# A change to a kernel

A Trainium2 kernel in raw Bass. Each change is traced through the code before it is run; then its result is given, and at the end why.

## The inputs

From the reference program:

~~~python
kernel_name = 'mk_conv_seq_d2_conv_nchw256_r2_7018dc'
~~~

The reference program's inputs, by name, type and shape:

~~~text
x: float32 [4, 128, 32, 32]
L0_conv_W_in1: float32 [512, 128]
L0_conv_conv_w1: float32 [256, 4]
L0_conv_conv_b1: float32 [256]
L0_conv_W_x1: float32 [40, 256]
L0_conv_W_dt1: float32 [256, 8]
L0_conv_b_dt1: float32 [256]
L0_conv_A_log1: float32 [256, 16]
L0_conv_D_skip1: float32 [256]
L0_conv_W_out1: float32 [128, 256]
L0_conv_W_in2: float32 [512, 128]
L0_conv_conv_w2: float32 [256, 4]
L0_conv_conv_b2: float32 [256]
L0_conv_W_x2: float32 [40, 256]
L0_conv_W_dt2: float32 [256, 8]
L0_conv_b_dt2: float32 [256]
L0_conv_A_log2: float32 [256, 16]
L0_conv_D_skip2: float32 [256]
L0_conv_W_out2: float32 [128, 256]
L1_conv_gamma0: float32 [128]
L1_conv_beta0: float32 [128]
L1_conv_w0: float32 [128, 128, 3, 3]
L1_conv_gamma1: float32 [128]
L1_conv_beta1: float32 [128]
L1_conv_w1: float32 [128, 128, 3, 3]
~~~

## The kernel

This version passes the check below. Parts that the changes do not touch are left out, as marked.

~~~python
from contextlib import ExitStack
import concourse.bass as bass
from concourse import mybir
ALU = mybir.AluOpType
ACT = mybir.ActivationFunctionType
AX = mybir.AxisListType
F32 = mybir.dt.float32
BF16 = mybir.dt.bfloat16
NB, C, H, W = 4, 128, 32, 32
HW = H * W
D = C
L = W
E_IN = 2 * D
HALVES = E_IN // 128
NST = 16
RANK = D // 16
VECTORS = 3
KCONV = 4
TOKENS = NB * HW
CHUNK = 512
CSEQ = CHUNK // L
BLOCKS = CHUNK // 128
MAMBAS = 2
CHUNKS_PER_IMAGE = HW // CHUNK
ITEMS_PER_IMAGE = CHUNKS_PER_IMAGE * MAMBAS
ITEMS = NB * ITEMS_PER_IMAGE
LAST = ITEMS * NST
BC = 2 * NST
PARTS = 3
LPAD = KCONV - 1
TAPS = 9
EPS = 1e-5
HP, WP = H + 2, W + 2
TILES = NB * 2
ROWS = H // 2
WCOUNT = C * C * TAPS
SLOTS = 8
PAIRS = 2
PRODUCTS = 2
FAR = 1e33
A_LEAST = 1e-30
TURNED = (2, 5, 8, 11, 14)
PLAIN = tuple(s for s in range(NST) if s not in TURNED)
POOL_C = (2, 3, 5, 8, 9, 11, 14, 15)
DVE_C = tuple(s for s in range(NST) if s not in POOL_C)
B_GROUPS = ((0, 1), (3, 4), (6, 7), (9, 10), (12, 13), (15,))
C_GROUPS = tuple((s, s + 1) for s in range(0, NST, 2))
PE_TAPS = {14: ((2, 0), (2, 1)), 15: ((2, 2), (2, 3)), 0: ((1, 4), (1, 5)), 1: ((1, 6),), 2: ((1, 7),)}
PE_OUT = {10: (0,), 11: (1, 2), 12: (3,)}
POOL_B = {0: (4,), 2: (6,), 3: (7,), 5: (9,), 6: (10,), 8: (12,), 9: (13,), 11: (15,), 13: (16,), 14: (17,), 15: (19,)}
AT_POST = 3
SUM_LAG = 3
AT_SILU = 3
AT_Z = 4
AT_DBC = 5
AT_DT = 6
AT_EXP = 7
AT_LOST = 8
AT_LN = 9
AT_ADD = 10
AT_U = 11
AT_B_TOK = 11
AT_TURN = (13, 14)
AT_OUT = 13
AT_KERNELS = (11, 12, 13)
AT_STATS = 8
def before(states, n):
    return n // NST * len(states) + sum(s < n % NST for s in states)
def mamba_conv_kernel(nc, t, out):
    x = t["x"]
    ctx = ExitStack()
    with ctx:
        def sb(name, shape, dt=F32):
            return ctx.enter_context(nc.sbuf_tensor(name, shape, dt))
        def sem(name):
            return ctx.enter_context(nc.semaphore(name))
        ident = sb("ident", [128, 128])
        ident2 = sb("ident2", [128, 64])
        d_diag = [sb(f"d_diag{m}", [128, HALVES, 64]) for m in range(2)]
        eps = sb("eps", [128, 1])
        state = sb("state", [128, SLOTS, HALVES, CHUNK])
        raw = state[:, :, :, :].rearrange("p a h n -> p (a h n)")
        raw_used = [0]
        def staged(columns):
            raw_used[0] += columns
            assert raw_used[0] <= SLOTS * HALVES * CHUNK
            return raw[:, raw_used[0] - columns:raw_used[0]]
        XROWS = BC + RANK
        w_in_raw = [staged(4 * 128).rearrange("p (a d) -> p a d", a=4) for m in range(2)]
        w_x_raw = [staged(E_IN)[0:XROWS, :] for m in range(2)]
        w_dt_raw = [staged(HALVES * XROWS).rearrange("p (a r) -> p a r", a=HALVES) for m in range(2)]
        w_out_raw = [staged(E_IN) for m in range(2)]
        vectors_raw = [staged(128)[0:VECTORS * HALVES, :] for m in range(2)]
        w_tap_raw = [staged(HALVES * KCONV * 128).rearrange("p (h k d) -> p h k d", h=HALVES, k=KCONV)
                     for m in range(2)]
        w_tap = [sb(f"w_tap{m}", [128, HALVES, KCONV, 128]) for m in range(2)]
        w_z = [sb(f"w_z{m}", [128, HALVES, 128]) for m in range(2)]
        w_x = [sb(f"w_x{m}", [128, HALVES, XROWS]) for m in range(2)]
        w_dt = [sb(f"w_dt{m}", [XROWS, E_IN]) for m in range(2)]
        w_out = [sb(f"w_out{m}", [128, HALVES, 128]) for m in range(2)]
        conv_w = [sb(f"conv_w{m}", [128, HALVES, KCONV]) for m in range(2)]
        vectors = [sb(f"vectors{m}", [128, VECTORS * HALVES]) for m in range(2)]
        conv_b, b_dt, d_skip = ([vectors[m][:, HALVES * v:HALVES * v + HALVES] for m in range(2)]
                                for v in range(VECTORS))
        a_neg = [sb(f"a_neg{m}", [128, HALVES, NST]) for m in range(2)]
        k_t = [sb(f"k_t{n}", [128, TAPS, 128], BF16) for n in range(2)]
        k_abs = sb("k_abs", [128, 2])
        k_mean = sb("k_mean", [128, 2])
        k_mean_sq = sb("k_mean_sq", [128, 2])
        gamma = [sb(f"gamma{n}", [128, 1]) for n in range(2)]
        beta = [sb(f"beta{n}", [128, 1]) for n in range(2)]
        x_tok = sb("x_tok", [128, TOKENS // 128, 128])
        k_room = sb("k_room", [128, TOKENS // 128, 128])
        y_gated = [r[:, :, :].rearrange("p a d -> p (a d)").rearrange("p (g n) -> p g n", g=4)
                   for r in (x_tok, k_room)]
        tok = k_room[:, :, :].rearrange("p a d -> p (a d)")
        k_raw = [tok[:, n * C * TAPS:(n + 1) * C * TAPS] for n in range(2)]
        k_sign = [tok[:, (4 + n) * C * TAPS // 2:(5 + n) * C * TAPS // 2].bitcast(BF16) for n in range(2)]
        ones = tok[:, 3 * C * TAPS:3 * C * TAPS + 128]
        ident16 = tok[:, 3 * C * TAPS + 128:3 * C * TAPS + 192].bitcast(BF16)
        x_t = sb("x_t", [128, TOKENS // L, LPAD + L])
        x_flat = x_t[:, :, :].rearrange("p q l -> p (q l)")
        X_IMAGE = (HW // L) * (LPAD + L)
        res = [x_flat[:, b * X_IMAGE:b * X_IMAGE + HW] for b in range(NB)]
        xc = [sb(f"xc{m}", [128, HALVES, CHUNK]) for m in range(2)]
        gate = [sb(f"gate{m}", [128, HALVES, CHUNK]) for m in range(2)]
        dt = [sb(f"dt{m}", [128, HALVES, CHUNK]) for m in range(2)]
        u = sb("u", [128, HALVES, CHUNK])
        u_tok = sb("u_tok", [128, BLOCKS, E_IN])
        b_tok = [sb(f"b_tok{m}", [128, BLOCKS, NST]) for m in range(2)]
        product = [sb(f"product{j}", [128, BLOCKS, E_IN]) for j in range(PRODUCTS)]
        dbc = sb("dbc", [XROWS, CHUNK])
        sp_e = sb("sp_e", [128, HALVES, CHUNK])
        sp_l = sb("sp_l", [128, HALVES, CHUNK])
        b_wide = sb("b_wide", [128, len(PLAIN), CHUNK])
        c_wide = sb("c_wide", [128, NST, CHUNK])
        c_flat = c_wide[:, :, :].rearrange("p s n -> p (s n)")
        PAD_WORDS = NB * HP * WP // 2
        pad = [c_flat[:, p * PAD_WORDS:(p + 1) * PAD_WORDS].bitcast(BF16).rearrange(
            "p (b h w) -> p b h w", b=NB, h=HP) for p in range(PARTS)]
        act_f, act_r = sp_e, sp_l
        bc_rows = [nc.dram_tensor(f"bc_rows{j}", [BC, CHUNK], F32, kind="Internal").ap() for j in range(2)]
        stats = sb("stats", [128, TILES, 6])
        mv = sb("mv", [128, 2])
        bn_tmp = sb("bn_tmp", [128, 4])
        bn_ab = sb("bn_ab", [128, 4])
        bn_a = [bn_ab[:, n:n + 1] for n in range(2)]
        bn_b = [bn_ab[:, 2 + n:3 + n] for n in range(2)]
        banks = ctx.enter_context(nc.psum_tensor("bank", [128, 8, CHUNK], F32))
        bank = [banks[:, i, :] for i in range(8)]
        pair = [banks[:, HALVES * j:HALVES * j + HALVES, :] for j in range(PAIRS)]
        y_sum = banks[:, 4:6, :]
        work = [bank[6], bank[7]]
        works = banks[:, 6:8, :]
        load_w = [sem(f"load_w{m}") for m in range(2)]
        load_x = sem("load_x")
        load_res = [sem(f"load_res{b}") for b in range(NB)]
        load_k = sem("load_k")
        consts = sem("consts")
        zeros = sem("zeros")
        pads_zero = sem("pads_zero")
        identities = sem("identities")
        twin_ready = sem("twin_ready")
        a_exp = sem("a_exp")
        a_ready = sem("a_ready")
        taps_ready = sem("taps_ready")
        k_signed = sem("k_signed")
        k_mm = sem("k_mm")
        k_copied = sem("k_copied")
        k_summed = sem("k_summed")
        k_mean_ready = sem("k_mean_ready")
        setup_mm = sem("setup_mm")
        setup_act = sem("setup_act")
# ... lines 174 to 207 left out
        diag_ready = sem("diag_ready")
        gated = sem("gated")
        out_mm = sem("out_mm")
        res_added = sem("res_added")
# ... lines 212 to 225 left out
        def wait(eng, semaphore, count):
            if count > 0:
                eng.wait_ge(semaphore, count)
        def wait_output(eng, n):
            if n % NST in POOL_C:
                wait(eng, output_pool, before(POOL_C, n + 1))
            else:
                wait(eng, output_dve, before(DVE_C, n + 1))
        def wait_pair_free(eng, n):
            last = n - PAIRS
            if last < 0:
                return
            if last % NST in POOL_C:
                wait(eng, scanned, last + 1)
            else:
                wait(eng, output_dve, before(DVE_C, last + 1))
        def wait_slot_free(eng, n):
            wait(eng, summed, n - SLOTS + 1)
        def image_output(k):
            half = k % ITEMS_PER_IMAGE
            return half if k >= ITEMS_PER_IMAGE and half < 2 else None
        def outputs_before(k):
            return 2 * (k // ITEMS_PER_IMAGE - 1) + k % ITEMS_PER_IMAGE
        def inner(part, n):
            b, r = n // 2, ROWS * (n % 2)
            return pad[part][:, b, 1 + r:1 + r + ROWS, 1:1 + W]
        def tile(n):
            return state[:, n % SLOTS, :, :]
        def flat(halves):
            return halves.rearrange("p h n -> p (h n)")
        def over_halves(row):
            return row.unsqueeze(1).to_broadcast([128, HALVES, CHUNK])
        def res_half(n):
            return res[n // 2][:, n % 2 * CHUNK:(n % 2 + 1) * CHUNK]
        def load_x_tokens(eng, first, last):
            rows = x.rearrange("b c h w -> (b c h w)").rearrange("(a p d) -> p a d", p=128, d=D)
            a, b = first * CHUNK // 128, last * CHUNK // 128
            eng.dma_start(x_tok[:, a:b, :], rows[:, a:b, :]).then_inc(load_x, 16)
        def load_matrices(eng, m):
            s, w = str(m + 1), t[f"L0_conv_W_x{m + 1}"]
            eng.dma_start(w_in_raw[m][:, :, :],
                          t[f"L0_conv_W_in{s}"].rearrange("(a p) d -> p a d", p=128)).then_inc(load_w[m], 16)
            eng.dma_start(w_x_raw[m][0:BC, :], w[RANK:RANK + BC, :]).then_inc(load_w[m], 16)
            eng.dma_start(w_x_raw[m][BC:XROWS, :], w[0:RANK, :]).then_inc(load_w[m], 16)
            rows = t[f"L0_conv_W_out{s}"].rearrange("c (h i q) -> c i h q", h=HALVES, i=2)
            for i in range(2):
                eng.dma_start(w_out_raw[m][:, 128 * i:128 * i + 128].rearrange("c (h q) -> c h q", h=HALVES),
                              rows[:, i, :, :]).then_inc(load_w[m], 16)
        def load_vectors(eng, m):
            s = str(m + 1)
            eng.dma_start(conv_w[m][:, :, :],
                          t[f"L0_conv_conv_w{s}"].rearrange("(a p) k -> p a k", p=128)).then_inc(load_w[m], 16)
            eng.dma_start(a_neg[m][:, :, :],
                          t[f"L0_conv_A_log{s}"].rearrange("(a p) n -> p a n", p=128)).then_inc(load_w[m], 16)
            for v, name in enumerate(("conv_b", "b_dt", "D_skip")):
                eng.dma_start(vectors_raw[m][HALVES * v:HALVES * v + HALVES, :],
                              t[f"L0_conv_{name}{s}"].rearrange("(a p) -> a p", p=128)).then_inc(load_w[m], 16)
            eng.wait_ge(zeros, m + 1)
            eng.dma_start(w_dt_raw[m][:, :, BC:],
                          t[f"L0_conv_W_dt{s}"].rearrange("(a p) r -> p a r", p=128)).then_inc(load_w[m], 16)
        W_LOADS = 16 * (1 + 2 + 2 + 1 + 1 + VECTORS + 1)
        K_LOADS = 16 * 2 * 3
        def weight_groups(m):
            for h in range(HALVES):
                yield ("w", m, [w_tap_raw[m][:, h, k, :] for k in range(KCONV)], 128, (0, 128),
                       w_tap[m][:, h, :, :].rearrange("p k e -> p (k e)"))
            yield ("z", m, [w_in_raw[m][:, HALVES + h, :] for h in range(HALVES)], 128, (0, 128),
                   w_z[m][:, :, :].rearrange("p i (h q) -> p h i q", h=HALVES))
            yield ("w", m, [w_x_raw[m][:, 128 * h:128 * h + 128] for h in range(HALVES)], XROWS, (0, 128),
                   w_x[m][:, :, :].rearrange("p a e -> p (a e)"))
            yield ("w", m, [w_dt_raw[m][:, h, :] for h in range(HALVES)], 128, (BC, XROWS), w_dt[m][BC:, :])
            yield ("w", m, [vectors_raw[m]], VECTORS * HALVES, (0, 128), vectors[m][:, :])
            yield ("w", m, [w_out_raw[m][:, 128 * h:128 * h + 128] for h in range(HALVES)], 128, (0, 128),
                   w_out[m][:, :, :].rearrange("p a e -> p (a e)"))
        def x_group(g):
            return ("x", g, [x_tok[:, 4 * g + a, :] for a in range(4)], 128, (0, 128),
                    x_t[:, g * CSEQ:(g + 1) * CSEQ, LPAD:])
        GROUPS = [*weight_groups(0), x_group(0)]
        FIRST = len(GROUPS)
        GROUPS += [*weight_groups(1), *(x_group(g) for g in range(1, TOKENS // CHUNK))]
        NG = len(GROUPS)
        assert FIRST % 2 == 0 and NG % 2 == 0 and NG - FIRST <= NST - 2
        X_LOADS = [1, 2] + [3] * (TOKENS // CHUNK - 2)
        QUARTERS = [(0, 0), (1, 1), (0, 1), (1, 0)]
        SETUP_BANKS = 3
        def setup_bank(g):
            return bank[3 + g % SETUP_BANKS]
        def setup_copy(eng, copy, g, done):
            what, _, sources, cols, (lo, hi), target = GROUPS[g]
            src = setup_bank(g)[lo:hi, 0:cols * len(sources)]
            if what == "x":
                src = src.rearrange("p (q l) -> p q l", l=L)
            if what == "z":
                src = src.rearrange("p (h i q) -> p h i q", h=HALVES, i=2)
            eng.wait_ge(setup_mm, g + 1)
            copy(target, src).then_inc(done, 1)
        @block.sync
        def _(sp):
            load_matrices(sp, 0)
            load_x_tokens(sp, 1, 2)
            load_matrices(sp, 1)
            load_x_tokens(sp, 2, TOKENS // CHUNK)
            for n in range(2):
                sp.dma_start(k_raw[n], t[f"L1_conv_w{n}"].rearrange("o i a b -> o (i a b)")).then_inc(load_k, 16)
                sp.dma_start(gamma[n][:, :], t[f"L1_conv_gamma{n}"].rearrange("(p a) -> p a", a=1)).then_inc(load_k, 16)
                sp.dma_start(beta[n][:, :], t[f"L1_conv_beta{n}"].rearrange("(p a) -> p a", a=1)).then_inc(load_k, 16)
            def store_rows(k):
                if k >= 2:
                    for q in range(len(B_GROUPS)):
                        sp.wait_ge(b_loaded[q], 16 * (k - 1))
                    for q in range(len(C_GROUPS)):
                        sp.wait_ge(c_loaded[q], 16 * (k - 1))
                sp.wait_ge(dbc_ready, k + 1)
                sp.dma_start(bc_rows[k % 2], dbc[0:BC, :]).then_inc(rows_stored, 16)
                sp.wait_ge(rows_stored, 16 * (k + 1))
            def spread(wide, first, k, row, count, loaded):
                sp.dma_start(wide[:, first:first + count, :].rearrange("p s n -> p (s n)"),
                             bc_rows[k % 2][row:row + count, :].rearrange("s n -> (s n)").unsqueeze(0)
                             .to_broadcast([128, count * CHUNK])).then_inc(loaded, 16)
            def spread_b(k, q):
                states = B_GROUPS[q]
                if k > 0:
                    sp.wait_ge(plain_input, before(PLAIN, NST * (k - 1) + states[-1] + 1))
                spread(b_wide, PLAIN.index(states[0]), k, states[0], len(states), b_loaded[q])
            def spread_c(k, q):
                if k > 0:
                    for s in C_GROUPS[q]:
                        wait_output(sp, NST * (k - 1) + s)
                spread(c_wide, C_GROUPS[q][0], k, NST + C_GROUPS[q][0], len(C_GROUPS[q]), c_loaded[q])
            for k in range(ITEMS):
# ... lines 356 to 369 left out
                spread_c(k, 7)
                if k % ITEMS_PER_IMAGE == ITEMS_PER_IMAGE - 1:
                    b = k // ITEMS_PER_IMAGE
                    sp.wait_ge(z_mm, 2 * (k + 1))
                    sp.dma_start(res[b], x[b].rearrange("c h w -> c (h w)")).then_inc(load_res[b], 16)
            for n in range(TILES):
                sp.wait_ge(y_ready, n + 1)
                b, half = n // 2, n % 2
                sp.dma_start(out[b].rearrange("c h w -> c (h w)")[:, half * CHUNK:(half + 1) * CHUNK],
                             res_half(n)).then_inc(y_stored, 16)
            sp.wait_ge(y_stored, 16 * TILES)
        @block.gpsimd
        def _(pool):
# ... lines 383 to 396 left out
            def times_b(n):
                if n >= LAST:
                    return
                k, s = n // NST, n % NST
                wait(pool, u_ready, k + 1)
                group = next(q for q in range(len(B_GROUPS)) if s in B_GROUPS[q])
                wait(pool, b_loaded[group], 16 * (k + 1))
                wait_slot_free(pool, n)
                pool.tensor_tensor(tile(n), u[:, :, :], over_halves(b_wide[:, PLAIN.index(s), :]),
                                   ALU.mult).then_inc(plain_input, 1)
            def times_c(n):
                if n < 0 or n % NST not in POOL_C:
                    return
                wait(pool, scanned, n + 1)
                wait(pool, c_loaded[n % NST // 2], 16 * (n // NST + 1))
                pool.tensor_tensor(tile(n), tile(n), over_halves(c_wide[:, n % NST, :]),
                                   ALU.mult).then_inc(output_pool, 1)
            def prepare(k, s):
                if k >= ITEMS:
# ... lines 416 to 422 left out
                if s == AT_U:
# ... lines 424 to 426 left out
                    wait(pool, plain_input, before(PLAIN, NST * k))
                    pool.tensor_tensor(u[:, :, :], dt[m][:, :, :], xc[m][:, :, :], ALU.mult).then_inc(u_ready, 1)
                    wait(pool, u_ready, k + 1)
                    pool.memset(dt[m][:, :, :].rearrange("p h (q l) -> p (h q) l", l=L)[:, :, 0:1],
# ... lines 431 to 445 left out
        @block.scalar
        def _(act):
            def copy(o, i_):
                return act.activation(o, i_, ACT.Copy)
            load_x_tokens(act, 0, 1)
            for m in range(2):
                load_vectors(act, m)
            def a_log(m):
                act.wait_ge(load_w[m], W_LOADS)
                act.activation(a_neg[m][:, :, :], a_neg[m][:, :, :], ACT.Exp).then_inc(a_exp, 1)
            def kernels(s):
                if s == AT_KERNELS[0] - 1:
                    act.wait_ge(load_k, K_LOADS)
                    for n in range(2):
                        act.activation(k_sign[n], k_raw[n], ACT.Sign).then_inc(k_signed, 1)
                if s in AT_KERNELS[:2]:
                    n = AT_KERNELS.index(s)
                    act.wait_ge(k_mm, n + 1)
                    copy(k_t[n][:, 0:8, :].rearrange("p a e -> p (a e)"), work[0].bitcast(BF16)).then_inc(k_copied, 1)
            def plain_decays(n):
                if n >= LAST or n % NST in TURNED:
                    return
                k, s = n // NST, n % NST
                wait(act, dt_far, k + 1)
                wait_pair_free(act, n)
                for h in range(HALVES):
                    act.activation(pair[n % PAIRS][:, h, :], dt[k % 2][:, h, :], ACT.Exp,
                                   scale=a_neg[k % 2][:, h, s:s + 1]).then_inc(plain_decay, 1)
            def turned_decays(n):
                if n >= LAST:
                    return
                k, s = n // NST, n % NST
                wait(act, dt_far, k + 1)
                wait_slot_free(act, n)
                for h in range(HALVES):
                    act.activation(tile(n)[:, h, :], dt[k % 2][:, h, :], ACT.Exp,
                                   scale=a_neg[k % 2][:, h, s:s + 1]).then_inc(turned_decay, 1)
            def products(n):
                if n >= LAST:
                    return
                k, s = n // NST, n % NST
                j = before(TURNED, n)
                wait(act, u_tok_ready, 2 * k + 2)
                wait(act, b_tok_ready, k + 1)
                wait(act, turned_input, j - PRODUCTS + 1)
                for blk in range(BLOCKS):
                    act.activation(product[j % PRODUCTS][:, blk, :], u_tok[:, blk, :], ACT.Identity,
                                   scale=b_tok[k % 2][:, blk, s:s + 1]).then_inc(product_ready, 1)
            def prepare(k, s):
                if k >= ITEMS:
                    return
                m = k % 2
                if s == AT_SILU:
                    wait(act, u_ready, k - 1)
                    for h in range(HALVES):
                        wait(act, taps_mm, 2 * k + h + 1)
                        act.activation(xc[m][:, h, :], work[h], ACT.Silu, bias=conv_b[m][:, h:h + 1]).then_inc(xc_ready, 1)
                if s == AT_Z:
                    wait(act, gated, k - 1)
                    for h in range(HALVES):
                        wait(act, z_mm, 2 * k + h + 1)
                        act.activation(gate[m][:, h, :], work[h], ACT.Silu).then_inc(gate_ready, 1)
                    act.preload_act_table_set("natural_log_exp_and_others")
                if s == AT_DBC:
                    wait(act, dbc_mm, k + 1)
                    wait(act, rows_stored, 16 * k)
                    copy(dbc[:, :], work[0][0:XROWS, :]).then_inc(dbc_ready, 1)
                if s == AT_B_TOK + 1:
                    wait(act, b_tok_mm, k + 1)
                    wait(act, product_ready, BLOCKS * len(TURNED) * (k - 1))
                    copy(b_tok[m][:, :, :], work[1][:, 0:BLOCKS * BC].rearrange(
                        "p (a n) -> p a n", n=BC)[:, :, 0:NST]).then_inc(b_tok_ready, 1)
                if s == AT_DT:
                    wait(act, lost_ready, k)
                    wait(act, ln_ready, k)
                    wait(act, plain_decay, HALVES * len(PLAIN) * (k - 1))
                    wait(act, turned_decay, HALVES * len(TURNED) * (k - 1))
                    for h in range(HALVES):
                        wait(act, dt_mm, 2 * k + h + 1)
                        act.activation(sp_e[:, h, :], work[h], ACT.Abs, bias=b_dt[m][:, h:h + 1]).then_inc(abs_ready, 1)
                        act.activation(dt[m][:, h, :], work[h], ACT.Relu, bias=b_dt[m][:, h:h + 1]).then_inc(relu_ready, 1)
                if s == AT_EXP:
                    wait(act, abs_ready, 2 * k + 2)
                    act.activation(sp_e[:, :, :], sp_e[:, :, :], ACT.Exp, scale=-1.0).then_inc(exp_ready, 1)
                    wait(act, exp_ready, k + 1)
                    wait(act, relu_ready, 2 * k + 2)
                    act.activation(works, sp_e[:, :, :], ACT.Identity, bias=1.0).then_inc(one_ready, 1)
                if s == AT_LN:
                    wait(act, lost_ready, k + 1)
                    act.activation(works, sp_e[:, :, :], ACT.Ln, bias=1.0).then_inc(ln_ready, 1)
                if s in AT_TURN:
                    j = AT_TURN.index(s)
                    wait(act, u_tok_mm, 2 * k + j + 1)
                    wait(act, product_ready, BLOCKS * len(TURNED) * k)
                    copy(u_tok[:, 2 * j:2 * j + 2, :].rearrange("p a d -> p (a d)"), work[1]).then_inc(u_tok_ready, 1)
            a_log(0)
            for g in range(0, FIRST, 2):
                setup_copy(act, copy, g, setup_act)
            act.wait_ge(setup_dve, FIRST // 2)
            for k in range(-1, ITEMS):
                for s in range(NST):
                    n = NST * k + s
                    if k < 0 and s == 0:
                        a_log(1)
                    if k < 0 and s % 2 == 0 and FIRST + s < NG:
                        setup_copy(act, copy, FIRST + s, setup_act)
                    if k < 0 and s == NST - 2:
                        act.wait_ge(a_ready, 2)
                        act.wait_ge(setup_dve, NG // 2)
                    if s == 2 and k >= 0:
                        products(NST * k + 8)
                    if n + 1 >= 0 and s != 9:
                        plain_decays(n + 1)
                    if s == 8 and k >= 0:
                        plain_decays(n + 2)
                    if s == 0 and k >= 0:
                        turned_decays(NST * k + 2)
# ... lines 563 to 588 left out
                def normalized(n, target, three_d):
                    src = res_half(n) if layer == 0 else bank[n][:, :]
                    if three_d:
                        src = src.rearrange("p (r w) -> p r w", w=W)
                    return act.activation(target, src, ACT.Relu, bias=bn_b[layer][:, 0:1],
                                          scale=bn_a[layer][:, 0:1])
# ... lines 595 to 605 left out
        def _(dve):
# ... lines 607 to 610 left out
            def scale_taps(m):
                dve.wait_ge(load_w[m], W_LOADS)
                for h in range(HALVES):
                    dve.tensor_tensor(w_tap_raw[m][:, h, :, :],
                                      w_in_raw[m][:, h, :].unsqueeze(1).to_broadcast([128, KCONV, 128]),
                                      conv_w[m][:, h, :].unsqueeze(2).to_broadcast([128, KCONV, 128]),
                                      ALU.mult).then_inc(taps_ready, 1)
            def negate(m):
                dve.wait_ge(a_exp, m + 1)
                dve.tensor_scalar(a_neg[m][:, :, :], a_neg[m][:, :, :], A_LEAST, -1.0, ALU.max,
                                  ALU.mult).then_inc(a_ready, 1)
            scale_taps(0)
            negate(0)
            for g in range(1, FIRST, 2):
                setup_copy(dve, dve.tensor_copy, g, setup_dve)
            scale_taps(1)
            def kernels(s):
                if s == AT_KERNELS[0]:
                    dve.wait_ge(load_k, K_LOADS)
                if s in AT_KERNELS[:2]:
                    n = AT_KERNELS.index(s)
                    dve.tensor_reduce(k_abs[:, n:n + 1], k_raw[n], AX.X, ALU.add,
                                      apply_absolute_value=True).then_inc(k_summed, 1)
                if s == AT_KERNELS[2]:
                    dve.wait_ge(k_mm, 3)
                    for n in range(2):
                        dve.tensor_copy(k_t[n][:, 8, :],
                                        work[0][:, 64 * n:64 * n + 64].bitcast(BF16)).then_inc(k_copied, 1)
                    dve.tensor_scalar(k_mean[:, :], work[0][:, 256:258], 1.0 / WCOUNT, None,
                                      ALU.mult).then_inc(k_mean_ready, 1)
                    dve.wait_ge(k_mean_ready, 1)
                    dve.tensor_tensor(k_mean_sq[:, :], k_mean[:, :], k_mean[:, :], ALU.mult).then_inc(k_mean_ready, 1)
            def scan(n):
                s = n % NST
                if s in TURNED:
                    wait(dve, turned_decay, HALVES * before(TURNED, n + 1))
                    wait(dve, turned_input, before(TURNED, n + 1))
                    decay, source = tile(n), pair[n % PAIRS]
                else:
                    wait(dve, plain_input, before(PLAIN, n + 1))
                    wait(dve, plain_decay, HALVES * before(PLAIN, n + 1))
                    decay, source = pair[n % PAIRS], tile(n)
                target = tile(n) if s in POOL_C else pair[n % PAIRS]
                dve.tensor_tensor_scan(flat(target), flat(decay), flat(source), 0.0,
                                       ALU.mult, ALU.add).then_inc(scanned, 1)
            def times_c(n):
                k, s = n // NST, n % NST
                if s in POOL_C:
                    return
                wait(dve, c_loaded[s // 2], 16 * (k + 1))
                wait(dve, scanned, n + 1)
                dve.tensor_tensor(tile(n), pair[n % PAIRS], over_halves(c_wide[:, s, :]),
                                  ALU.mult).then_inc(output_dve, 1)
            def prepare(k, s):
                if k >= ITEMS:
                    return
                m = k % 2
                if s == AT_LOST:
                    wait(dve, one_ready, k + 1)
                    wait(dve, dt_ready, k)
                    dve.scalar_tensor_tensor(sp_l[:, :, :], works, 1.0, sp_e[:, :, :],
                                             ALU.subtract, ALU.subtract).then_inc(lost_ready, 1)
                if s == AT_ADD:
                    wait(dve, ln_ready, k + 1)
                    wait(dve, rest_ready, k + 1)
                    dve.tensor_tensor(dt[m][:, :, :], works, sp_l[:, :, :], ALU.add).then_inc(dt_ready, 1)
            def post(k):
                m, j, b = k % 2, k // 2 % 2, k // ITEMS_PER_IMAGE
                wait(dve, summed, NST * (k + 1))
                wait(dve, gate_ready, 2 * k + 2)
                if b >= 2:
                    wait(dve, out_mm, 2 * (b - 1))
                dve.tensor_tensor(y_gated[b % 2][:, 2 * m:2 * m + 2, j * CHUNK:(j + 1) * CHUNK], y_sum,
                                  gate[m][:, :, :], ALU.mult).then_inc(gated, 1)
            def skip_diagonal(m):
                dve.wait_ge(twin_ready, 2)
                dve.wait_ge(setup_dve, (5 + FIRST * m) // 2 + 1)
                for h in range(HALVES):
                    dve.tensor_scalar(d_diag[m][:, h, :], ident2[:, :], d_skip[m][:, h:h + 1], None,
                                      ALU.mult).then_inc(diag_ready, 1)
            def add_output(b, part, bank_):
                wait(dve, out_mm, 2 * b + part + 1)
                if part == 0:
                    dve.wait_ge(load_res[b], 16)
                dst = res_half(2 * b + part)
                dve.tensor_tensor(dst, dst, bank_, ALU.add).then_inc(res_added, 1)
            def statistics(layer, n):
                if layer == 0:
                    dve.wait_ge(res_added, n // 2 * 2 + 2)
                    src = res_half(n)
                else:
                    dve.wait_ge(conv_mm, n + 1)
                    src = bank[n][:, :]
                dve.bn_stats(stats[:, n, :], src).then_inc(stat_done, 1)
            for k in range(-1, ITEMS):
                for s in range(NST):
                    n = NST * k + s
                    if k < 0:
                        if s == 0:
                            negate(1)
                        if s % 2 == 1 and FIRST + s < NG:
                            setup_copy(dve, dve.tensor_copy, FIRST + s, setup_dve)
                        if s == NST - 1:
                            for m in range(2):
                                skip_diagonal(m)
                    else:
                        if s == AT_POST and k > 0:
                            post(k - 1)
                        scan(n)
                        times_c(n)
                    prepare(k + 1, s)
                    if s == AT_OUT and image_output(k) is not None:
                        add_output(k // ITEMS_PER_IMAGE - 1, image_output(k), work[0])
                    if k == ITEMS - 1 and 0 <= s - AT_STATS < TILES - 2:
                        statistics(0, s - AT_STATS)
                    if k == 0:
                        kernels(s)
            post(ITEMS - 1)
            for part in range(2):
                add_output(NB - 1, part, work[part])
            for layer in range(2):
                for n in range(TILES - 2 if layer == 0 else 0, TILES):
                    statistics(layer, n)
                dve.wait_ge(stat_done, TILES * (layer + 1))
                dve.bn_aggr(mv[:, :], stats[:, :, :].rearrange("p a b -> p (a b)")).then_inc(bn_mv, 1)
                dve.wait_ge(bn_std, layer + 1)
                q = 3 * layer
                dve.reciprocal(bn_tmp[:, 1:2], bn_tmp[:, 0:1]).then_inc(bn_step, 1)
                dve.wait_ge(bn_step, q + 1)
                if layer == 0:
                    dve.tensor_tensor(bn_a[0][:, :], bn_tmp[:, 1:2], gamma[0][:, :], ALU.mult).then_inc(bn_step, 1)
                else:
                    dve.scalar_tensor_tensor(bn_a[1][:, :], bn_tmp[:, 1:2], k_mean[:, 0:1], gamma[1][:, :],
                                             ALU.mult, ALU.mult).then_inc(bn_step, 1)
                dve.wait_ge(bn_step, q + 2)
                dve.wait_ge(bn_mv, layer + 1)
                dve.tensor_tensor(bn_tmp[:, 2:3], mv[:, 0:1], bn_a[layer][:, :], ALU.mult).then_inc(bn_step, 1)
                dve.wait_ge(bn_step, q + 3)
                dve.tensor_tensor(bn_b[layer][:, :], beta[layer][:, :], bn_tmp[:, 2:3],
# ... lines 750 to 763 left out
            for n in range(TILES):
                dst = res_half(n)
                dve.wait_ge(conv_mm, TILES + n + 1)
                dve.scalar_tensor_tensor(dst, bank[n][:, :], k_mean[:, 1:2], dst,
                                         ALU.mult, ALU.add).then_inc(y_ready, 1)
        @block.tensor
        def _(pe):
            def transposes(g):
# ... lines 772 to 780 left out
                for j, src in enumerate(sources):
                    rows = src.shape[0]
                    mm = pe.transpose(setup_bank(g)[0:src.shape[1], cols * j:cols * j + rows], src,
                                      ident[0:rows, 0:rows])
                mm.then_inc(setup_mm, 1)
            def kernels(s):
                if s == AT_KERNELS[0]:
                    pe.wait_ge(dt_ready, 2)
                    pe.wait_ge(k_signed, 2)
                if s in AT_KERNELS[1:]:
                    pe.wait_ge(k_copied, s - AT_KERNELS[0])
                if s in AT_KERNELS[:2]:
                    taps = k_sign[AT_KERNELS.index(s)].rearrange("p (i q) -> p q i", q=TAPS)
                    for q in range(8):
                        mm = pe.transpose(work[0][:, 64 * q:64 * q + 64].bitcast(BF16), taps[:, q, :], ident16[:, :])
                    mm.then_inc(k_mm, 1)
                if s == AT_KERNELS[2]:
                    for n in range(2):
                        taps = k_sign[n].rearrange("p (i q) -> p q i", q=TAPS)
                        pe.transpose(work[0][:, 64 * n:64 * n + 64].bitcast(BF16), taps[:, 8, :], ident16[:, :])
                    pe.wait_ge(k_summed, 2)
                    pe.matmul(work[0][:, 256:258], ones[:, :], k_abs[:, :]).then_inc(k_mm, 1)
            def by_sequence(psum):
                return psum.rearrange("p (q l) -> p q l", l=L)
            def chunk_of(k, first):
                return x_t[:, k // 2 * CSEQ:(k // 2 + 1) * CSEQ, first:first + L]
            def project(k, part):
                if k >= ITEMS:
                    return
                h, tap = part // KCONV, part % KCONV
                if part == 0:
                    wait(pe, dt_ready, k)
                    if k >= 2 and image_output(k - 2) is not None:
                        wait(pe, res_added, outputs_before(k - 2) + 1)
                    if k == 2:
                        pe.wait_ge(k_copied, 4)
                        pe.wait_ge(k_mean_ready, 1)
                if part == KCONV:
                    wait(pe, u_tok_ready, 2 * k)
                mm = pe.matmul(by_sequence(work[h]), w_tap[k % 2][:, h, tap, :], chunk_of(k, tap),
                               start=(tap == 0), stop=(tap == KCONV - 1))
                if tap == KCONV - 1:
                    mm.then_inc(taps_mm, 1)
            def turn_input(n):
                if n % NST not in TURNED:
                    return
                j = before(TURNED, n)
                wait(pe, product_ready, BLOCKS * (j + 1))
                wait_pair_free(pe, n)
                for blk in range(BLOCKS):
                    for h in range(HALVES):
                        mm = pe.transpose(pair[n % PAIRS][:, h, 128 * blk:128 * blk + 128],
                                          product[j % PRODUCTS][:, blk, 128 * h:128 * h + 128], ident[:, :])
                mm.then_inc(turned_input, 1)
            def sum_quarter(b, h, weights, source, first, last):
                rows = slice(64 * b, 64 * b + 64)
                return pe.matmul(y_sum[64 * h:64 * h + 64, b, :], weights[rows, :], source[rows, h, :],
                                 start=first, stop=last)
            def sum_states(n):
                if n < 0:
                    return
                k, m = n // NST, n // NST % 2
                if n % NST == 0:
                    wait(pe, gated, k)
                    wait(pe, xc_ready, 2 * k + 2)
                    if k < 2:
                        pe.wait_ge(diag_ready, HALVES * (m + 1))
                    for b, h in QUARTERS:
                        sum_quarter(b, h, d_diag[m][:, h, :], xc[m], True, False)
                wait_output(pe, n)
                for b, h in QUARTERS:
                    mm = sum_quarter(b, h, ident2[:, :], tile(n), False, n % NST == NST - 1)
                mm.then_inc(summed, 1)
            def prepare(k, s):
                if k >= ITEMS:
                    return
                m = k % 2
                if s == AT_Z:
                    for h in range(HALVES):
                        wait(pe, xc_ready, 2 * k + h + 1)
                        pe.matmul(by_sequence(work[h]), w_z[m][:, h, :], chunk_of(k, LPAD)).then_inc(z_mm, 1)
                if s == AT_DBC:
                    wait(pe, gate_ready, 2 * k + 1)
                    for h in range(HALVES):
                        mm = pe.matmul(work[0][0:XROWS, :], w_x[m][:, h, :], xc[m][:, h, :],
                                       start=(h == 0), stop=(h == HALVES - 1))
                    mm.then_inc(dbc_mm, 1)
                if s == AT_DT:
                    wait(pe, dbc_ready, k + 1)
                    for h in range(HALVES):
                        if h == 1:
                            wait(pe, gate_ready, 2 * k + 2)
                        pe.matmul(work[h], w_dt[m][BC:, 128 * h:128 * h + 128], dbc[BC:, :]).then_inc(dt_mm, 1)
                if s == AT_B_TOK:
                    wait(pe, dt_ready, k + 1)
                    for blk in range(BLOCKS):
                        mm = pe.transpose(work[1][:, BC * blk:BC * blk + BC], dbc[0:BC, 128 * blk:128 * blk + 128],
                                          ident[0:BC, 0:BC])
                    mm.then_inc(b_tok_mm, 1)
                if s in AT_TURN:
                    j = AT_TURN.index(s)
                    if j == 0:
                        wait(pe, u_ready, k + 1)
                        wait(pe, b_tok_ready, k + 1)
                    else:
                        wait(pe, u_tok_ready, 2 * k + 1)
                    for i in range(2):
                        for h in range(HALVES):
                            mm = pe.transpose(work[1][:, E_IN * i + 128 * h:E_IN * i + 128 * h + 128],
                                              u[:, h, 128 * (2 * j + i):128 * (2 * j + i) + 128], ident[:, :])
                    mm.then_inc(u_tok_mm, 1)
            def project_out(b, r, place):
                q = r % 4
                wait(pe, gated, ITEMS_PER_IMAGE * (b + 1))
                for g in range(4):
                    mm = pe.matmul(place[:, 128 * q:128 * q + 128],
                                   y_gated[b % 2][:, g, r:HW:8], w_out[g // 2][:, g % 2, :],
                                   start=(g == 0), stop=(g == 3), skip_group_check=True)
                if q == 3:
                    mm.then_inc(out_mm, 1)
            pe.wait_ge(identities, 2)
            pe.wait_ge(zeros, 3)
            for g in range(FIRST):
                transposes(g)
            pe.wait_ge(setup_act, FIRST // 2)
            pe.wait_ge(setup_dve, FIRST // 2)
            for part in range(HALVES * KCONV):
                project(0, part)
            for k in range(-1, ITEMS):
                for s in range(NST):
                    n = NST * k + s
                    if k < 0 and FIRST + s < NG:
                        transposes(FIRST + s)
                    if k < 0 and s == NST - 2:
                        pe.wait_ge(twin_ready, 2)
                        pe.wait_ge(consts, 4)
                        pe.wait_ge(setup_act, NG // 2)
                        pe.wait_ge(setup_dve, NG // 2)
                    if k >= 0 and n + 1 < LAST:
                        turn_input(n + 1)
                    prepare(k + 1, s)
                    sum_states(n - SUM_LAG)
                    if image_output(k) is not None:
                        for r in PE_OUT.get(s, ()):
                            if r == 0:
                                wait(pe, dt_ready, k + 2)
                            project_out(k // ITEMS_PER_IMAGE - 1, 4 * image_output(k) + r, work[0])
                    if k == 0:
                        kernels(s)
                    for ahead, part in PE_TAPS.get(s, ()):
                        if k + ahead > 0:
                            project(k + ahead, part)
            for n in range(LAST - 3, LAST):
                sum_states(n)
            for r in range(8):
                project_out(NB - 1, r, work[r // 4])
            for layer in range(2):
                for n in range(TILES):
                    b, r = n // 2, ROWS * (n % 2)
                    for part in range(PARTS):
                        if n % 2 == 0:
                            pe.wait_ge((act_hi, act_mid, act_lo)[part], TILES * layer + n + 2)
                            if layer == 1 and part == 0:
                                pe.wait_ge(act_full, TILES + n + 2)
                        for q in range(TAPS):
                            src = pad[part][:, b, r + q // 3:r + q // 3 + ROWS, q % 3:q % 3 + W]
                            mm = pe.matmul(bank[n][:, :].rearrange("p (r w) -> p r w", w=W), k_t[layer][:, q, :], src,
                                           start=(q == 0 and part == 0), stop=(q == TAPS - 1 and part == PARTS - 1))
                    mm.then_inc(conv_mm, 1)
_INS = ['x'] + [f'L0_conv_{n}{m}' for m in (1, 2) for n in
                ('W_in', 'conv_w', 'conv_b', 'W_x', 'W_dt', 'b_dt', 'A_log', 'D_skip', 'W_out')] + \
       [f'L1_conv_{n}' for n in ('gamma0', 'beta0', 'w0', 'gamma1', 'beta1', 'w1')]
def kernel(**inputs):
    import numpy as _np
    import concourse.bacc as _bacc
# ... lines 956 to 959 left out
    for name in _INS:
        a = _np.ascontiguousarray(inputs[name])
        arrays[f"in_{name}_dram"] = a
        tensors[name] = nc.dram_tensor(f"in_{name}_dram", a.shape, _mybir.dt.from_np(a.dtype),
                                       kind="ExternalInput").ap()
    out = nc.dram_tensor("out_0_dram", (NB, C, H, W), F32, kind="ExternalOutput").ap()
# ... lines 966 to 969 left out
~~~

## The check

Each version is built for the chip and then run in the instruction-level simulator with its race detector on. The run must end, and the outputs must be finite and agree with the reference within bounds. A version can fail by a data race, a semaphore race, a deadlock, NaN or inf, wrong values, a read of memory that it has not written, or a refusal by the build. The simulator fills memory that was never written with NaN and refuses most reads of bytes that still belong to an earlier tile.

## Change 1, to the kernel above

~~~diff
--- before.py
+++ after.py
@@ -111,8 +111,8 @@
         beta = [sb(f"beta{n}", [128, 1]) for n in range(2)]
         x_tok = sb("x_tok", [128, TOKENS // 128, 128])
         k_room = sb("k_room", [128, TOKENS // 128, 128])
-        y_gated = [r[:, :, :].rearrange("p a d -> p (a d)").rearrange("p (g n) -> p g n", g=4)
-                   for r in (x_tok, k_room)]
+        y_gated = [r[:, :, :].rearrange("p a d -> p (a d)").rearrange(
+            "p (m i j h c e) -> p m i j h c e", m=MAMBAS, i=4, j=2, h=HALVES, e=2) for r in (x_tok, k_room)]
         tok = k_room[:, :, :].rearrange("p a d -> p (a d)")
         k_raw = [tok[:, n * C * TAPS:(n + 1) * C * TAPS] for n in range(2)]
         k_sign = [tok[:, (4 + n) * C * TAPS // 2:(5 + n) * C * TAPS // 2].bitcast(BF16) for n in range(2)]
@@ -680,8 +680,10 @@
                 wait(dve, gate_ready, 2 * k + 2)
                 if b >= 2:
                     wait(dve, out_mm, 2 * (b - 1))
-                dve.tensor_tensor(y_gated[b % 2][:, 2 * m:2 * m + 2, j * CHUNK:(j + 1) * CHUNK], y_sum,
-                                  gate[m][:, :, :], ALU.mult).then_inc(gated, 1)
+                dve.tensor_tensor(y_gated[b % 2][:, m, :, j, :, :, :].rearrange("p i h c e -> p (h c) i e"),
+                                  y_sum.rearrange("p h (c i e) -> p (h c) i e", i=4, e=2),
+                                  gate[m][:, :, :].rearrange("p h (c i e) -> p (h c) i e", i=4, e=2),
+                                  ALU.mult).then_inc(gated, 1)
             def skip_diagonal(m):
                 dve.wait_ge(twin_ready, 2)
                 dve.wait_ge(setup_dve, (5 + FIRST * m) // 2 + 1)
@@ -894,7 +896,7 @@
                 wait(pe, gated, ITEMS_PER_IMAGE * (b + 1))
                 for g in range(4):
                     mm = pe.matmul(place[:, 128 * q:128 * q + 128],
-                                   y_gated[b % 2][:, g, r:HW:8], w_out[g // 2][:, g % 2, :],
+                                   y_gated[b % 2][:, g // 2, r // 2, :, g % 2, :, r % 2], w_out[g // 2][:, g % 2, :],
                                    start=(g == 0), stop=(g == 3), skip_group_check=True)
                 if q == 3:
                     mm.then_inc(out_mm, 1)
~~~

### Trace

1. Hunks, in diff order.
 - `y_gated`: the view of `x_tok` and `k_room` changes from `[128, 4, 1024]` to seven dims `p m i j h c e`. No allocation changes.
 - `post`: the DVE `tensor_tensor` has a new output pattern, and `y_sum` (banks 4 and 5) and `gate[m]` are re-viewed. Its waits and `gated` stay.
 - `project_out`: the stationary operand becomes `[:, g // 2, r // 2, :, g % 2, :, r % 2]`. `w_out`, `place` and `out_mm` stay.

2. View arithmetic. `x_tok` and `k_room` hold 32*128 = 4096 words per partition. The fixed factors are 2*4*2*2*2 = 64, so c = 64. Strides in words: e 1, c 2, h 128, j 256, i 512, m 2048. The last element is 2048 + 3*512 + 256 + 128 + 126 + 1 = 4095, which is in bounds.

3. Can the output merge `(h c)`? After m and j are fixed, the dims are i(512,4), h(128,2), c(2,64), e(1,2). Since 64*2 = 128 equals h's stride, the merge gives step 2, count 128. The output is `[128, 128, 4, 2]` with steps 2, 512, 1.
 For `y_sum`, h has stride 512 and c stride 8 count 64, and 64*8 = 512, so it merges; steps are 8, 2, 1. `gate[m]` is contiguous and gives the same. All three shapes are 128,4,2 over the free dims.

4. Is this operand form legal on DVE? The Trainium skill's DVE scalar-operand page calls the tensor_tensor layout three 3-D patterns, and its SBUF page puts partitions in a separate channel count, with later dims as element steps. Three free dims therefore fit. There is one PSUM tensor input (`y_sum`) and one SBUF input, the output is fp32 in SBUF, and all start at partition 0. The two-PSUM-input fault does not arise.

5. Do written values land where they are read? Position in a chunk is 8c + 2i + e, and `post` writes it at (m, i, j, h, c, e).
 - k = 0: m 0, j 0; words i*512 + 0..255.
 - k = 1: m 1, j 0; the same plus 2048.
 - k = 2: m 0, j 1; i*512 + 256..511.
 - k = 15: m 1, j 1, b 3, in `k_room`.
 Four posts tile all 4096 words without overlap.

6. Reader for r = 5, g = 3: m 1, i 2, h 1, e 1, over j and c. Those are tokens 512j + 8c + 4 + 1. The old `r:HW:8` gave 8t + 5 for t = 0..127; with t = 64j + c this is 512j + 8c + 5, the same tokens in the same order. r = 0 gives i 0, e 0; r = 7 gives i 3, e 1. `w_out[g // 2][:, g % 2, :]` pairs with the same m and h. The sum over g is unchanged, as is its order.

7. Is a stationary operand `[128, 2, 64]` acceptable? Its steps are 256 and 2, and they do not merge (64*2 = 128, not 256). It has 128 columns, matching 128 output partitions of `place[:, 128 * q:128 * q + 128]`. The skill's SBUF page reports stationary operands read with a later dim stepping one row, so a several-dim stationary pattern exists in the hardware. K is 128 partitions from dim 0, stepping one row. A builder test that looks only at one lhsT dim is not shown; this remains the main uncertainty.

8. Aliases: each post now touches different bytes, so does an early post hit live setup data? `x_tok`: the x groups are transposed by the end of k = -1, and PE waits `setup_act` and `setup_dve` at `NG // 2` before any sum. `post(0)` waits `summed` 16, after that point.
 `k_room`: the first write is `post(4)`, waiting `summed` 80. PE reads of `k_sign`, `ones` and `ident16` finish with `k_mm` 3, and `project(2, 0)` waits `k_copied` 4 and `k_mean_ready` 1. ACT's `k_raw` reads are covered by `k_signed` 2, and DVE's `k_raw` reads by `k_summed` 2, both waited on by PE. Any subset of these bytes is free by then.

9. Buffer reuse: does a wider footprint overrun PE's reads? For b = 2, k = 8, `wait(dve, out_mm, 2 * (b - 1))` asks 2, meaning both halves of image 0 are out. For b = 3 it asks 4. Both halves read every j and m of the buffer, and the wait precedes every post of the new image. In the other direction `wait(pe, gated, ITEMS_PER_IMAGE * (b + 1))` asks 4, 8, 12, 16, all writes of that image. No partial-region assumption is used.

10. PSUM: `post` still reads banks 4 and 5 after `summed` 16(k+1), and PE's next start in them waits `gated`. The traversal order in the two banks stays linear. The group flags in `project_out` are untouched, and no increment changed, so no new cycle is formed.

11. Weighing: the layout is a bijection applied equally by writer and reader, with the waits covering whole buffers. The riskiest new access is the two-dim stationary read, ordered by `wait(pe, gated, ITEMS_PER_IMAGE * (b + 1))` and matched in size by its 128 columns. A pass is forecast, with builder refusal the residual risk.

Verdict before the run: it passes the check (chance of passing: 88 in 100).

### Result

The version was refused by the build.

~~~text
AssertionError: matmul: the stationary operand (lhsT) lowers to [[4096, 128], [256, 2], [2, 64]], which must be a [K, M] pattern with exactly one free dimension (got 3 dims including the partition dim); slice or rearrange lhsT so its free dims merge (the compiler back end: "RHS AP can only have one free dimension")
  line 968, in kernel: mamba_conv_kernel(nc, tensors, out)
  line 771, in mamba_conv_kernel: @block.tensor
  line 929, in _: project_out(k // ITEMS_PER_IMAGE - 1, 4 * image_output(k) + r, work[0])
  line 898, in project_out: mm = pe.matmul(place[:, 128 * q:128 * q + 128],
~~~

## Trying a fix

The build refuses `lhsT` `[[4096, 128], [256, 2], [2, 64]]`: partitions, then j, then c. Step 7 computed that these free dims cannot merge, since 64*2 = 128 is not 256, but left the builder's limit open; the limit is one free dimension. The change's view sets it off by putting h between j and c, and line 898 reads through it. A repair that keeps the matmul undivided must make j and c one run. With h outside j, c steps 2 and j steps 128, so 128 tokens merge. Then h steps 256 and `post` can no longer merge `(h c)` in its output; this repair gives it one instruction per half. Another semaphore orders the halves and keeps `gated` at one increment per item. This keeps the adjacent pairs and the undivided matmul.

~~~diff
--- before.py
+++ after.py
@@ -113,5 +113,5 @@
         k_room = sb("k_room", [128, TOKENS // 128, 128])
         y_gated = [r[:, :, :].rearrange("p a d -> p (a d)").rearrange(
-            "p (m i j h c e) -> p m i j h c e", m=MAMBAS, i=4, j=2, h=HALVES, e=2) for r in (x_tok, k_room)]
+            "p (m i h n e) -> p m i h n e", m=MAMBAS, i=4, h=HALVES, e=2) for r in (x_tok, k_room)]
         tok = k_room[:, :, :].rearrange("p a d -> p (a d)")
         k_raw = [tok[:, n * C * TAPS:(n + 1) * C * TAPS] for n in range(2)]
@@ -208,4 +208,5 @@
         diag_ready = sem("diag_ready")
         gated = sem("gated")
+        gated_low = sem("gated_low")
         out_mm = sem("out_mm")
         res_added = sem("res_added")
@@ -681,8 +682,11 @@
                 if b >= 2:
                     wait(dve, out_mm, 2 * (b - 1))
-                dve.tensor_tensor(y_gated[b % 2][:, m, :, j, :, :, :].rearrange("p i h c e -> p (h c) i e"),
-                                  y_sum.rearrange("p h (c i e) -> p (h c) i e", i=4, e=2),
-                                  gate[m][:, :, :].rearrange("p h (c i e) -> p (h c) i e", i=4, e=2),
-                                  ALU.mult).then_inc(gated, 1)
+                for h in range(HALVES):
+                    if h == 1:
+                        wait(dve, gated_low, k + 1)
+                    dve.tensor_tensor(y_gated[b % 2][:, m, :, h, 64 * j:64 * j + 64, :].rearrange("p i c e -> p c i e"),
+                                      y_sum[:, h, :].rearrange("p (c i e) -> p c i e", i=4, e=2),
+                                      gate[m][:, h, :].rearrange("p (c i e) -> p c i e", i=4, e=2),
+                                      ALU.mult).then_inc((gated_low, gated)[h], 1)
             def skip_diagonal(m):
                 dve.wait_ge(twin_ready, 2)
@@ -897,5 +901,5 @@
                 for g in range(4):
                     mm = pe.matmul(place[:, 128 * q:128 * q + 128],
-                                   y_gated[b % 2][:, g // 2, r // 2, :, g % 2, :, r % 2], w_out[g // 2][:, g % 2, :],
+                                   y_gated[b % 2][:, g // 2, r // 2, g % 2, :, r % 2], w_out[g // 2][:, g % 2, :],
                                    start=(g == 0), stop=(g == 3), skip_group_check=True)
                 if q == 3:
~~~

The stationary operand now has one free dimension, step 2 and count 128, in the old token order. Each half of `post` has three free dims, the form the DVE builder already accepted. The second half starts only after the first completes, so `gated` still covers both and its counts stand. New risks are one more semaphore and an unprinted reader of the view; both look small beside the matched layout. Chance of passing: 91 in 100.

The patched version passed the check.

The run confirms that the build takes the re-laid stationary operand and that the two halves of `post` give right values; the patched version was not run on a chip. The patch cures the fault for the check. It gives up the single `post` instruction, and its wait on `gated_low` holds the second half until the first completes. The need of that wait is not proven.

## Why change 1 failed

The deciding rule is in the build's message: lhsT must be a `[K, M]` pattern whose free dims merge into exactly one. Before the change `project_out` kept to it, because `y_gated[b % 2][:, g, r:HW:8]` has one free dim, step 8 and count 128, across both chunks of an image.

On a chip. The build refuses this version, so no program exists and nothing reaches a chip.

The trace in hindsight. Step 7 went wrong. It had the arithmetic that decides the case and then accepted the operand because "a several-dim stationary pattern exists in the hardware". A measured access on silicon was taken as leave from the build. It named the builder's test as the main uncertainty, yet step 11 left it as a residual risk and closed the new access with a wait and a column count, neither of which bears on the operand's form. The printed code gave a warning: the old stationary read has one free dim, and so have other printed ones, such as `w_tap[k % 2][:, h, tap, :]`, while several-dim patterns appear as the moving operand `chunk_of(k, tap)`.

Step 8 calls `post(4)` the first write to `k_room`. That is right among the posts, since b = 1 starts at k = 4; the kernel's setup, such as the load of `k_raw`, writes it earlier. The index, token and stride counts in steps 2, 3, 5 and 6 hold, but none of them tests the form of the stationary operand.

To carry over. When a change re-lays a buffer that a matmul reads as its stationary operand, write out that operand's steps and counts and check that its free dims merge into exactly one, as the build's message demands. Matching element counts and a hardware pattern that allows more dims do not show that the build accepts it.
